# Trimming a repeated semaphore wait in the attention output normalisation, and peeling more turns from the router and shared-expert loops on two engines

A Trainium2 kernel in raw Bass, reviewed for correctness before it was run.

## The reference

~~~python
import numpy as np
import jax
import jax.numpy as jnp
def _softmax(x, axis=-1):
    return jax.nn.softmax(x, axis=axis)
def _gelu(x):
    return jax.nn.gelu(x, approximate=True)
def _silu(x):
    return jax.nn.silu(x)
def _sigmoid(x):
    return jax.nn.sigmoid(x)
def _layernorm(x, axis=-1, eps=1e-05):
    m = jnp.mean(x, axis=axis, keepdims=True)
    v = jnp.var(x, axis=axis, keepdims=True)
    return (x - m) / jnp.sqrt(v + eps)
def _scatter_add(tgt, idx, src, axis=0):
    return tgt.at[idx].add(src)
def _segment_sum(src, seg, n):
    return jax.ops.segment_sum(src, seg, n)
kernel_name = 'mk_xattn_ffn_d1_seqx_r8_f3c8b1'
def setup_inputs(seed: int=0):
    np.random.seed(seed)
    _w = jnp.asarray
    def _rec_inputs():
        import jax
        import jax.numpy as jnp
        _rk = jax.random.key(seed)
        x = -0.0002928 + 1 * jax.random.normal(jax.random.fold_in(_rk, 1), (64, 64, 256), jnp.float32)
        _lenS = 64 - jax.random.randint(jax.random.fold_in(_rk, 7), (64,), 0, max(1, 64 // 4) + 1, jnp.int32)
        _lenS2 = 64 - jax.random.randint(jax.random.fold_in(_rk, 8), (64,), 0, max(1, 64 // 4) + 1, jnp.int32)
        _ctx_2048P = jax.random.normal(jax.random.fold_in(_rk, 11), (64, 16, 256), jnp.float32)
        _ctx_2048c = jax.random.dirichlet(jax.random.fold_in(_rk, 511), 0.3 * jnp.ones((16,), jnp.float32), (64, 64))
        _ctx_2048t = jnp.einsum('bsk,bkd->bsd', _ctx_2048c, _ctx_2048P)
        _ctx_2048t = _ctx_2048t * jax.lax.rsqrt(jnp.mean(jnp.square(_ctx_2048t)) + 1e-12) * 0.953939
        ctx_2048 = -1.39393e-06 + 0.999914 * (_ctx_2048t + 0.3 * jax.random.normal(jax.random.fold_in(_rk, 611), (64, 64, 256), jnp.float32))
        return (x, ctx_2048)
    x, ctx_2048 = _rec_inputs()
    def _L0_xattn_setup():
        import math
        import jax, jax.numpy as jnp
        import numpy as np
        N_HEADS = 8
        CHANNELS = 64
        K_CH = CHANNELS // N_HEADS
        THETA = 10000.0
        def _rope_freqs(length, dim):
            inv_freq = 1.0 / THETA ** (jnp.arange(0, dim, 2, dtype=jnp.float32) / dim)
            f = jnp.arange(length, dtype=jnp.float32)[:, None] * inv_freq[None, :]
            return jnp.concatenate([f, f], axis=-1)
        def _apply_rotary(pos, t):
            half = t.shape[-1] // 2
            rot = jnp.concatenate([-t[..., half:], t[..., :half]], axis=-1)
            return t * jnp.cos(pos) + rot * jnp.sin(pos)
        def _proj(inp, W, b):
            return jnp.einsum('oc,bct->bot', W, inp) + b[None, :, None]
        key = jax.random.key(seed)
        ks = jax.random.split(key, 10)
        B, C, T = (4, CHANNELS, 256)
        bound = math.sqrt(6.0 / (C + C))
        def w(k):
            return jax.random.uniform(k, (C, C), jnp.float32, -bound, bound)
        return {'x': jax.random.normal(ks[0], (B, C, T), jnp.float32), 'c': jax.random.normal(ks[1], (B, C, T), jnp.float32), 'Wq': w(ks[2]), 'bq': jnp.zeros((C,), jnp.float32), 'Wk': w(ks[3]), 'bk': jnp.zeros((C,), jnp.float32), 'Wv': w(ks[4]), 'bv': jnp.zeros((C,), jnp.float32), 'Wo': w(ks[5]), 'bo': jnp.zeros((C,), jnp.float32)}
    _L0_xattn_all = _L0_xattn_setup()
    _L0_xattn_in = {k: v for k, v in _L0_xattn_all.items() if k in ('Wq', 'bq', 'Wk', 'bk', 'Wv', 'bv', 'Wo', 'bo')}
    del _L0_xattn_all
    def _L0_ffn_setup():
        import jax, jax.numpy as jnp
        import numpy as np
        TOPK = 2
        NORM_TOPK = True
        SCALE = 1.0
        EPS = 1e-09
        key = jax.random.key(seed)
        ks = jax.random.split(key, 9)
        h, i, E = (256, 128, 16)
        std = 0.02
        return {'x': jax.random.normal(ks[0], (1, 256, h), jnp.float32), 'Wr': jax.random.normal(ks[1], (E, h), jnp.float32) * std, 'bias': jnp.zeros((E,), jnp.float32), 'Wg': jax.random.normal(ks[2], (E, h, i), jnp.float32) * std, 'Wu': jax.random.normal(ks[3], (E, h, i), jnp.float32) * std, 'Wd': jax.random.normal(ks[4], (E, i, h), jnp.float32) * std, 'sWg': jax.random.normal(ks[5], (h, i), jnp.float32) * std, 'sWu': jax.random.normal(ks[6], (h, i), jnp.float32) * std, 'sWd': jax.random.normal(ks[7], (i, h), jnp.float32) * std}
    _L0_ffn_all = _L0_ffn_setup()
    _L0_ffn_in = {k: v for k, v in _L0_ffn_all.items() if k in ('Wr', 'bias', 'Wg', 'Wu', 'Wd', 'sWg', 'sWu', 'sWd')}
    del _L0_ffn_all
    return {'x': x, 'ctx_2048': ctx_2048, 'L0_xattn_Wq': _L0_xattn_in['Wq'], 'L0_xattn_bq': _L0_xattn_in['bq'], 'L0_xattn_Wk': _L0_xattn_in['Wk'], 'L0_xattn_bk': _L0_xattn_in['bk'], 'L0_xattn_Wv': _L0_xattn_in['Wv'], 'L0_xattn_bv': _L0_xattn_in['bv'], 'L0_xattn_Wo': _L0_xattn_in['Wo'], 'L0_xattn_bo': _L0_xattn_in['bo'], 'L0_ffn_Wr': _L0_ffn_in['Wr'], 'L0_ffn_bias': _L0_ffn_in['bias'], 'L0_ffn_Wg': _L0_ffn_in['Wg'], 'L0_ffn_Wu': _L0_ffn_in['Wu'], 'L0_ffn_Wd': _L0_ffn_in['Wd'], 'L0_ffn_sWg': _L0_ffn_in['sWg'], 'L0_ffn_sWu': _L0_ffn_in['sWu'], 'L0_ffn_sWd': _L0_ffn_in['sWd']}
def reference(x, ctx_2048, L0_xattn_Wq, L0_xattn_bq, L0_xattn_Wk, L0_xattn_bk, L0_xattn_Wv, L0_xattn_bv, L0_xattn_Wo, L0_xattn_bo, L0_ffn_Wr, L0_ffn_bias, L0_ffn_Wg, L0_ffn_Wu, L0_ffn_Wd, L0_ffn_sWg, L0_ffn_sWu, L0_ffn_sWd):
    import jax
    import jax.numpy as jnp
    def _L0_xattn_ref(x, c, Wq, bq, Wk, bk, Wv, bv, Wo, bo):
        import math
        import jax, jax.numpy as jnp
        import numpy as np
        N_HEADS = 8
        CHANNELS = 64
        K_CH = CHANNELS // N_HEADS
        THETA = 10000.0
        def _rope_freqs(length, dim):
            inv_freq = 1.0 / THETA ** (jnp.arange(0, dim, 2, dtype=jnp.float32) / dim)
            f = jnp.arange(length, dtype=jnp.float32)[:, None] * inv_freq[None, :]
            return jnp.concatenate([f, f], axis=-1)
        def _apply_rotary(pos, t):
            half = t.shape[-1] // 2
            rot = jnp.concatenate([-t[..., half:], t[..., :half]], axis=-1)
            return t * jnp.cos(pos) + rot * jnp.sin(pos)
        def _proj(inp, W, b):
            return jnp.einsum('oc,bct->bot', W, inp) + b[None, :, None]
        b, _, t_t = x.shape
        t_s = c.shape[2]
        q_emb = _rope_freqs(t_t, K_CH)
        k_emb = _rope_freqs(t_s, K_CH)
        def split_heads(t):
            return t.reshape(b, N_HEADS, K_CH, t.shape[2]).transpose(0, 1, 3, 2)
        q = split_heads(_proj(x, Wq, bq))
        k = split_heads(_proj(c, Wk, bk))
        v = split_heads(_proj(c, Wv, bv))
        q = _apply_rotary(q_emb, q)
        k = _apply_rotary(k_emb, k)
        scores = jnp.einsum('bhtc,bhsc->bhts', q, k) / math.sqrt(K_CH)
        p_attn = jax.nn.softmax(scores, axis=-1)
        out = jnp.einsum('bhts,bhsc->bhtc', p_attn, v)
        out = out.transpose(0, 1, 3, 2).reshape(b, N_HEADS * K_CH, t_t)
        return _proj(out, Wo, bo)
    def _L0_ffn_ref(x, Wr, bias, Wg, Wu, Wd, sWg, sWu, sWd):
        import jax, jax.numpy as jnp
        import numpy as np
        TOPK = 2
        NORM_TOPK = True
        SCALE = 1.0
        EPS = 1e-09
        b, s, h = x.shape
        E = Wr.shape[0]
        xt = x.reshape(b * s, h)
        logits = xt @ Wr.T + bias
        probs = jax.nn.softmax(logits, axis=-1)
        topk_val, topk_idx = jax.lax.top_k(probs, TOPK)
        if NORM_TOPK:
            w = topk_val / (jnp.sum(topk_val, axis=-1, keepdims=True) + EPS)
        else:
            w = topk_val
        w = w * SCALE
        g = jnp.einsum('th,ehi->tei', xt, Wg)
        u = jnp.einsum('th,ehi->tei', xt, Wu)
        y = jnp.einsum('tei,eih->teh', jax.nn.silu(g) * u, Wd)
        oh = jax.nn.one_hot(topk_idx, E, dtype=x.dtype)
        routed = jnp.einsum('tke,tk,teh->th', oh, w, y)
        shared = jax.nn.silu(xt @ sWg) * (xt @ sWu) @ sWd
        return (routed + shared).reshape(b, s, h)
    x = x + _L0_xattn_ref(_layernorm(x, axis=-1), ctx_2048, L0_xattn_Wq, L0_xattn_bq, L0_xattn_Wk, L0_xattn_bk, L0_xattn_Wv, L0_xattn_bv, L0_xattn_Wo, L0_xattn_bo)
    x = x + _L0_ffn_ref(_layernorm(x, axis=-1), L0_ffn_Wr, L0_ffn_bias, L0_ffn_Wg, L0_ffn_Wu, L0_ffn_Wd, L0_ffn_sWg, L0_ffn_sWu, L0_ffn_sWd)
    return x
_drawn_inputs = setup_inputs
def setup_inputs(seed=0):
    import zlib
    import numpy as np
    out = dict(_drawn_inputs(seed))
    spreads = {'L0_xattn_bq': (0.0, 0.1),
     'L0_xattn_bk': (0.0, 0.676),
     'L0_xattn_bv': (0.0, 0.389),
     'L0_xattn_bo': (0.0, 0.333),
     'L0_ffn_bias': (0.0, 0.8)}
    factors = {'L0_ffn_Wr': 7.57,
     'L0_ffn_Wg': 7.009,
     'L0_ffn_Wu': 6.93,
     'L0_ffn_Wd': 6.93,
     'L0_ffn_sWg': 5.048,
     'L0_ffn_sWu': 4.928,
     'L0_ffn_sWd': 4.959}
    for name, (base, spread) in spreads.items():
        noise = np.random.default_rng([zlib.crc32(name.encode()), seed]).standard_normal(out[name].shape)
        drawn = base * np.exp(spread * noise) if base else spread * noise
        out[name] = jnp.asarray(drawn.astype(out[name].dtype))
    for name, factor in factors.items():
        out[name] = (out[name] * factor).astype(out[name].dtype)
    return out
~~~

## The kernel before

This version passed the check below.

Parts that the change does not touch are left out, as marked.

~~~python
from contextlib import ExitStack
import concourse.bass as bass
from concourse import mybir
ALU = mybir.AluOpType
ACT = mybir.ActivationFunctionType
AX = mybir.AxisListType
F32 = mybir.dt.float32
BF16 = mybir.dt.bfloat16
class Step:
    def __init__(self, r, i=None, turn=4):
        self.r, self.i, self.turn = r, i, turn
    def batch(self, off=0):
        return self.r + off if self.i is None else self.turn * self.i + (self.r + off)
    def pair(self, off=0):
        h = (self.r + off) // 2
        return h if self.i is None else self.turn // 2 * self.i + h
    def mod(self, n, off=0):
        return (self.r + off) % n
    def odd_pair(self, off=0):
        return (self.r + off) // 2 % 2
    def value(self, per_batch, add):
        v = per_batch * self.r + add
# ... lines 23 to 38 left out
def xattn_moe(nc, x, ctx_in, w6, bias6, rope, ident_in, w_router, b_router, w_gu, w_down, shared_gu, shared_down, counts, below, out):
    NB, C, T = 64, 64, 256
    P = 128
    H, D = 8, 8
    NP = NB // 2
    PARTS = 3
    KR = PARTS * PARTS * D
    MROW = 96
    SCALE = float(D) ** -0.5
    EPS = 1e-5
    E, I = 16, 128
    TT = NP
    NS = 80
    ROW = T + 4
    BIG = 1024.0
    slots = nc.dram_tensor("slots", (NS * P, ROW), F32, kind="Internal").ap()
    results = nc.dram_tensor("results", (2 * TT * P, T), F32, kind="Internal").ap()
    SLOTS = PARTS + 2 * PARTS - 1
    scratch = nc.dram_tensor("parts", (NB, SLOTS, C, T), BF16, kind="Internal").ap()
    with ExitStack() as stack:
        def sb(name, shape, dt=F32):
            return stack.enter_context(nc.sbuf_tensor(name, shape, dt))
        def psum(name):
            return stack.enter_context(nc.psum_tensor(name, [P, 512], F32))
        def sem(name):
            return stack.enter_context(nc.semaphore(name))
        X = sb("X", [P, NP, T])
# ... lines 66 to 83 left out
        QK = sb("QK", [P, 8, H, T], BF16)
        Q = [QK[:, i] for i in range(4)]
        K = [QK[:, 4 + i] for i in range(4)]
        M = sb("M", [P, 2, 2 * H])
# ... lines 88 to 90 left out
        V = [wide[:, 1024 * i:1024 * i + 1024].rearrange("p (s b h e) -> p s b h e", s=2, b=2, h=H) for i in range(2)]
        Pr = [sb(f"Pr{i}", [P, 2 * T]) for i in range(H)]
        O = sb("O", [P, 2 * T])
        rden = sb("rden", [P, 16])
        On = [sb(f"On{i}", [P, 2, P]) for i in range(2)]
        OT = sb("OT", [P, T])
# ... lines 97 to 99 left out
        XT = QK[:].bitcast(F32).rearrange("p a h t -> p (a h t)").rearrange("p (c n) -> p c n", c=2)
# ... lines 101 to 179 left out
        s_On = sem("s_On")
        s_BT = sem("s_BT")
        s_BTe = sem("s_BTe")
        s_WO = sem("s_WO")
# ... lines 184 to 231 left out
        FIRST, LAST = -8, 66
        LOOP = (4, 56)
        def steps(eng, step, first=FIRST, loop=LOOP, last=LAST, turn=4):
            for b in range(first, loop[0]):
                step(Step(b, None, turn))
# ... lines 237 to 245 left out
        def _(sp):
# ... lines 247 to 289 left out
            def step(at):
# ... lines 291 to 321 left out
                if at.r % 2 == 1 and at.has(5):
# ... lines 323 to 325 left out
                    dst = scratch.rearrange("(n b) s c t -> n b c s t", b=2)
                    for half in range(2):
                        to = dst[bass.ds(pair, 1), half:half + 1].rearrange("n b c s t -> (n b c) s t")
                        own = parts[C * half:C * half + C, p]
                        sp.dma_start(to[:, 0:2 * PARTS], own.rearrange("p s k t -> p (s k) t")).then_inc(s_ptw[p], 16)
                        sp.dma_start(to[:, 2 * PARTS:SLOTS], own[:, 1, 0:PARTS - 1, :]).then_inc(s_ptw[p], 16)
            steps(sp, step)
            def feed(at):
                if at.has(0, NS):
# ... lines 335 to 342 left out
            sp.wait_ge(s_owner, 1)
            steps(sp, feed, 0, (8, 72), NS, 8)
            for i in range(4):
                sp.wait_ge(s_put[i], 16 * (NS // 4))
            res = results[0:2 * TT * P].rearrange("(k g n p) t -> p g k n t", k=2, n=4, p=P)
            def gather(at):
# ... lines 349 to 354 left out
                if at.has(-1, TT // 4):
# ... lines 356 to 358 left out
                    sp.dma_start(out.rearrange("(g n p) t -> p g n t", n=4, p=P)[:, bass.ds(g, 1)].rearrange("p g n t -> p (g n) t"),
                                 X[:, bass.ds(4 * g, 4), :]).then_inc(s_o[m], 16)
            steps(sp, gather, 0, (2, 8), 9, 2)
            for i in range(2):
                sp.wait_ge(s_o[i], 16 * 4)
        @block.gpsimd
        def _(pool):
# ... lines 366 to 378 left out
            def step(at):
                if at.r % 2 == 0 and at.has(6):
# ... lines 381 to 393 left out
                    nc.gpsimd.tensor_tensor(parts[:, p, :, 2, :], rest[:], parts[:, p, :, 1, :],
                                            ALU.subtract).then_inc(s_pt, 1)
            steps(pool, step)
            ids = rows[:, :, T:T + 1].bitcast(mybir.dt.int32)
            nc.gpsimd.iota(ids, pattern=[[P, TT], [0, 1]], base=0, channel_multiplier=1).then_inc(s_id, 1)
# ... lines 399 to 409 left out
            def put(at):
                if at.has(-3, NS):
# ... lines 412 to 415 left out
                    pool.indirect_dma_start(
# ... lines 417 to 419 left out
                        bounds_check=2 * TT * P - 1, oob_is_err=False).then_inc(s_put[at.mod(4, -3)], 16)
            steps(pool, put, 0, (8, 80), NS + 3, 8)
        @block.scalar
        def _(act):
# ... lines 424 to 429 left out
            def step(at):
                for k in range(H):
# ... lines 432 to 446 left out
                    if k == 6 and at.r % 2 == 0 and at.has(-2):
                        wait(act, s_BT, at.pairs(-2, add=1))
                        wait(act, s_WO, at.pairs(-2))
                        nc.scalar.activation(OT[:], bank_b[:, 0:T], ACT.Copy).then_inc(s_BTe, 1)
            steps(act, step)
            act.wait_ge(s_mv2, NP)
            nc.scalar.activation(std2[:], mv2[:, :, 1], ACT.Sqrt, bias=eps[:, 0:1]).then_inc(s_std2, 1)
            def copies(at):
                if at.has(0, TT):
# ... lines 456 to 461 left out
                    nc.scalar.activation(XT[:, :, bass.ds(P * at.batch(), P)],
                                         tile_bank[at.mod(2)][:, 0:2 * P].rearrange("p (c n) -> p c n", c=2),
                                         ACT.Copy).then_inc(s_xte, 1)
            steps(act, copies, 0, (2, 32), TT, 2)
            act.wait_ge(s_ex, 1)
            nc.scalar.activation(PC[:], PB[:], ACT.Exp).then_inc(s_ex, 1)
            nc.scalar.activation(prob[:, 0, :], prob[:, 1, :], ACT.Exp).then_inc(s_ex, 1)
            def shared_silu(at):
                if at.has(0, 8):
                    wait(act, s_gu, at.value(1, 1))
                    wait(act, s_act, at.value(1, -1))
                    nc.scalar.activation(sg[:, at.mod(2), :], g_bank[at.mod(2)][:], ACT.Silu).then_inc(s_sil, 1)
            steps(act, shared_silu, 0, (2, 8), 8, 2)
            def slot_tile(at):
                if at.has(0, NS):
# ... lines 477 to 492 left out
            act.wait_ge(s_act, 8)
            steps(act, slot_tile, 0, (8, 80), NS + 2, 8)
        @block.vector
        def _(dve):
# ... lines 497 to 512 left out
            def rest_of_stats():
# ... lines 514 to 518 left out
                nc.vector.reciprocal(rstd1[:, 4:NP], std1[:, 4:NP]).then_inc(s_rstd1, 1)
            def products(bank, col, half, done, projected, at):
                wait(dve, projected, at.pairs(6, add=1))
                wait(dve, s_p1, at.pairs(6))
                nc.vector.scalar_tensor_tensor(rc[:, half, :], bank[:, 0:T], bias[:, col:col + 1],
                                               tab[:, 0, :], ALU.add, ALU.mult)
                nc.vector.scalar_tensor_tensor(rs[:, half, :], bank[:, T:2 * T], bias[:, col + 1:col + 2],
                                               tab[:, 1, :], ALU.add, ALU.mult).then_inc(done, 1)
            def step(at):
# ... lines 528 to 534 left out
                for k in range(H):
# ... lines 536 to 539 left out
                        if k == 3:
                            wait(dve, s_st2, at.pairs(-3, add=1))
                        if k == 4:
                            wait(dve, s_mvt, at.pairs(-3, add=1))
                    if at.has(2):
                        c = at.mod(2)
                        wait(dve, s_S, at.value(8, 16 + k + 1))
                        if k == 0:
                            wait(dve, s_msp, at.value(1, 1))
                        nc.vector.tensor_reduce(M[:, c, 2 * k:2 * k + 2],
                                                bank_s[k % 2][:].rearrange("p (a s) -> p a s", a=2),
                                                AX.X, ALU.max).then_inc(s_red, 1)
                    if k == 0 and at.r % 2 == 0 and at.has(6):
                        p = at.odd_pair(6)
                        pair = at.pair(6)
                        dve.wait_ge(s_rstd1, 1 if at.i is None and pair < 4 else 2)
                        wait(dve, s_qp, at.pairs(6, add=-1))
                        nc.vector.tensor_scalar(
                            xn[:, p, :], X[:, bass.ds(pair, 1), :].rearrange("p a t -> p (a t)"),
                            mv1[:, bass.ds(pair, 1), 0:1].rearrange("p a t -> p (a t)"),
                            rstd1[:, bass.ds(pair, 1)], ALU.subtract, ALU.mult).then_inc(s_xn, 1)
                    if k == 0 and at.r % 2 == 1 and at.has(-3):
                        pair = at.pair(-3)
                        xp = X[:, bass.ds(pair, 1), :].rearrange("p a t -> p (a t)")
                        wait(dve, s_WO, at.pairs(-3, add=1))
                        nc.vector.scalar_tensor_tensor(xp, bank_a[:, 0:T], beff[:, 0:1], xp,
                                                       ALU.add, ALU.add).then_inc(s_x2, 1)
                    if k == 2 and at.r % 2 == 1 and at.has(-3):
                        nc.vector.bn_stats(st2[:], X[:, bass.ds(at.pair(-3), 1), :]
                                           .rearrange("p a t -> p (a t)")).then_inc(s_st2, 1)
                    if k == 3 and at.r % 2 == 1 and at.has(-3):
                        nc.vector.bn_aggr(mvt[:], st2[:]).then_inc(s_mvt, 1)
                    if k == 4 and at.r % 2 == 1 and at.has(-3):
                        nc.vector.tensor_copy(mv2[:, bass.ds(at.pair(-3), 1), :]
                                              .rearrange("p a t -> p (a t)"), mvt[:]).then_inc(s_mv2, 1)
                    if k == 1 and at.has(1):
                        m = at.mod(2, 1)
                        bank = (bank_b if at.r % 2 else bank_a)[:].bitcast(BF16)
                        wait(dve, s_TM, at.value(1, 2))
                        v = 16 * ((at.r + 1) // 2)
                        wait(dve, s_mr[m], v if at.i is None else 32 * at.i + v)
                        nc.vector.tensor_copy(Mt[:, m, :], bank[0:4 * H, 0:P]).then_inc(s_tme, 1)
                    if k == 3 and at.r % 2 == 0 and at.has(6):
                        products(bank_b, 0, 0, s_rq, s_qp, at)
                    if k == 4 and at.r % 2 == 0 and at.has(6):
                        products(bank_a, 2, 1, s_rk, s_kp, at)
                    if k == 5 and at.has(-1):
                        o = bank_b[:].rearrange("p (g e) -> p g e", e=32)
                        wait(dve, s_T1, at.value(1, 0))
                        wait(dve, s_On, at.value(1, -1))
                        nc.vector.reciprocal(rden[:], o[:, :, D]).then_inc(s_rc, 1)
                        wait(dve, s_rc, at.value(1, 0))
                        wait(dve, s_BT, at.pairs(-1, add=-1))
                        half = at.mod(2, -1)
                        nc.vector.tensor_tensor(
                            On[at.odd_pair(-1)][:, :, C * half:C * half + C].rearrange("p a (h e) -> p a h e", e=D),
                            o[:, :, 0:D].rearrange("p (a h) e -> p a h e", a=2),
                            rden[:].rearrange("p (a h o) -> p a h o", a=2, o=1).to_broadcast([P, 2, H, D]),
                            ALU.mult).then_inc(s_On, 1)
                if at.i is None and at.r == -8:
                    pass
                if at.i is None and at.r == -4:
                    rest_of_stats()
            steps(dve, step)
            dve.wait_ge(s_std2, 1)
            nc.vector.reciprocal(rstd2[:], std2[:]).then_inc(s_rstd2, 1)
            dve.wait_ge(s_rstd2, 1)
            dve.wait_ge(s_mv2, NP)
            dve.wait_ge(s_wx, 16 * 18)
            def tokens(at):
                if at.has(0, TT):
                    n = at.batch()
                    wait(dve, s_xt, at.value(1, -1))
                    wait(dve, s_xcp, at.value(1, -1))
                    apart(dve)
                    nc.vector.tensor_scalar(
                        xs[:, at.mod(2), :], X[:, bass.ds(n, 1), :].rearrange("p a t -> p (a t)"),
                        mv2[:, bass.ds(n, 1), 0:1].rearrange("p a t -> p (a t)"), rstd2[:, bass.ds(n, 1)],
                        ALU.subtract, ALU.mult).then_inc(s_xs, 1)
                if at.has(-1, TT):
                    wait(dve, s_xte, at.value(1, 0))
                    wait(dve, s_lg, at.value(1, -2))
                    nc.vector.tensor_copy(xTs[at.mod(2, -1)][:], tile_bank[at.mod(2, -1)][:, 0:2 * P]
                                          .rearrange("p (c n) -> p c n", c=2)).then_inc(s_xts, 1)
                if at.has(-2, TT):
                    wait(dve, s_lg, at.value(1, -1))
                    apart(dve)
                    nc.vector.tensor_tensor(LG[:, bass.ds(E * at.batch(-2), E)], logit_bank[at.mod(2, -2)][:, 0:E],
                                            br[:], ALU.add).then_inc(s_lge, 1)
            steps(dve, tokens, 0, (2, 32), TT + 2, 2)
            done = [0]
            def then(ins):
                done[0] += 1
                ins.then_inc(s_rt, 1)
                dve.wait_ge(s_rt, done[0])
            def by_expert(t):
                return t[:].rearrange("p (n e) -> p n e", e=E)
            def over_experts(v):
                return v.rearrange("p (n o) -> p n o", o=1).to_broadcast([P, TT, E])
            def over_tiles(v):
                return v.rearrange("p (o e) -> p o e", o=1).to_broadcast([P, TT, E])
            dve.wait_ge(s_lge, TT)
            number = over_tiles(cnt[:, 0:E])
            for k, oh in enumerate((OH0, OH1)):
                logits = LG if k == 0 else PA
                then(nc.vector.tensor_reduce(m1[:, k, :], by_expert(logits), AX.X, ALU.max))
                then(nc.vector.tensor_tensor(by_expert(GE), by_expert(logits), over_experts(m1[:, k, :]), ALU.is_ge))
                then(nc.vector.tensor_tensor(by_expert(PB), by_expert(GE), number, ALU.mult))
                then(nc.vector.tensor_reduce(ix[:, k, :], by_expert(PB), AX.X, ALU.min))
                then(nc.vector.tensor_tensor(by_expert(oh), number, over_experts(ix[:, k, :]), ALU.is_equal))
                if k == 0:
                    then(nc.vector.scalar_tensor_tensor(PA[:], OH0[:], -3e38, LG[:], ALU.mult, ALU.add))
            nc.vector.tensor_tensor(MM[:], OH0[:], OH1[:], ALU.add).then_inc(s_mm, 1)
            nc.vector.tensor_tensor(prob[:, 1, :], m1[:, 1, :], m1[:, 0, :], ALU.subtract)
            nc.vector.tensor_tensor(by_expert(PB), by_expert(LG), over_experts(m1[:, 0, :]), ALU.subtract).then_inc(s_ex, 1)
            dve.wait_ge(s_pos, 1)
            then(nc.vector.memset(PA[:, 0:E], 0.0))
            then(nc.vector.tensor_copy(PA[:, E:TT * E], all_bank[:, 0:(TT - 1) * E]))
            a, b = PA, GE
            for d in (1, 2, 4, 8, 16):
                nc.vector.tensor_copy(b[:, 0:d * E], a[:, 0:d * E])
                then(nc.vector.tensor_tensor(b[:, d * E:], a[:, d * E:], a[:, 0:(TT - d) * E], ALU.add))
                a, b = b, a
            then(nc.vector.tensor_tensor(nt[:, 0, :], a[:, (TT - 1) * E:], all_bank[:, (TT - 1) * E:TT * E], ALU.add))
            then(nc.vector.tensor_tensor(b[:].rearrange("p (e n) -> p e n", e=E),
                                         nt[:, 0, :].rearrange("p (e o) -> p e o", o=1).to_broadcast([P, E, TT]),
                                         cnt[:, E:E + TT].rearrange("p (o n) -> p o n", o=1).to_broadcast([P, E, TT]),
                                         ALU.is_gt))
            then(nc.vector.tensor_reduce(nt[:, 1, :], b[:].rearrange("p (e n) -> p e n", e=E), AX.X, ALU.add))
            upto = cnt[:, E + TT + NS:].rearrange("p (e f) -> p e f", e=E)
            then(nc.vector.tensor_tensor(b[:, 0:E * E].rearrange("p (e f) -> p e f", e=E), upto,
                                         nt[:, 1, :].rearrange("p (o f) -> p o f", o=1).to_broadcast([P, E, E]), ALU.mult))
            then(nc.vector.tensor_reduce(nt[:, 2, :], b[:, 0:E * E].rearrange("p (e f) -> p e f", e=E), AX.X, ALU.add))
            then(nc.vector.tensor_tensor(nt[:, 3, :], nt[:, 2, :], nt[:, 1, :], ALU.subtract))
            then(nc.vector.tensor_tensor(a[:], a[:], before_bank[:], ALU.add))
            then(nc.vector.tensor_scalar(nt[:, 3, :], nt[:, 3, :], float(P), None, ALU.mult))
            then(nc.vector.tensor_tensor(by_expert(a), by_expert(a), over_tiles(nt[:, 3, :]), ALU.add))
            for k, oh in enumerate((OH0, OH1)):
                then(nc.vector.tensor_tensor(b[:], a[:], oh[:], ALU.mult))
                then(nc.vector.tensor_reduce(slot_f[:, k, :], by_expert(b), AX.X, ALU.add))
            nc.vector.tensor_copy(slot[:], slot_f[:]).then_inc(s_slot, 1)
            big = xg[0:1].rearrange("p a t -> p (a t)")[:, 0:NS * E].rearrange("p (j e) -> p j e", e=E)
            then(nc.vector.tensor_tensor(big, nt[0:1, 2, :].rearrange("p (o e) -> p o e", o=1).to_broadcast([1, NS, E]),
                                         cnt[0:1, E + TT:E + TT + NS].rearrange("p (j o) -> p j o", o=1)
                                         .to_broadcast([1, NS, E]), ALU.is_le))
            then(nc.vector.tensor_reduce(owner_f[:], big, AX.X, ALU.add))
            then(nc.vector.tensor_scalar(owner_f[:], owner_f[:], float(E - 1), None, ALU.min))
            nc.vector.tensor_copy(owner[:], owner_f[:]).then_inc(s_owner, 1)
            dve.wait_ge(s_ex, 3)
            then(nc.vector.tensor_reduce(prob[:, 2, :], by_expert(PC), AX.X, ALU.add))
            then(nc.vector.reciprocal(prob[:, 3, :], prob[:, 2, :]))
            then(nc.vector.tensor_tensor(prob[:, 1, :], prob[:, 0, :], prob[:, 3, :], ALU.mult))
            then(nc.vector.scalar_tensor_tensor(prob[:, 2, :], prob[:, 3, :], 1e-9, prob[:, 1, :], ALU.add, ALU.add))
            then(nc.vector.reciprocal(prob[:, 0, :], prob[:, 2, :]))
            nc.vector.tensor_tensor(gate[:, 0, :], prob[:, 3, :], prob[:, 0, :], ALU.mult)
            then(nc.vector.tensor_tensor(gate[:, 1, :], prob[:, 1, :], prob[:, 0, :], ALU.mult))
            def shared_rest(at):
                if at.has(0, 8):
                    wait(dve, s_sil, at.value(1, 1))
                    wait(dve, s_dn, at.value(1, -1))
                    nc.vector.tensor_tensor(aT[at.mod(2)][:], sg[:, at.mod(2), :], u_bank[at.mod(2)][:],
                                            ALU.mult).then_inc(s_act, 1)
                if at.has(-1, 8):
                    wait(dve, s_dn, at.value(1, 0))
                    apart(dve)
                    for half in range(2):
                        xp = X[:, bass.ds(4 * at.batch(-1) + 2 * half, 2), :]
                        last = nc.vector.tensor_tensor(xp, xp, y_bank[at.mod(2, -1)][half][:]
                                                       .rearrange("p (n t) -> p n t", n=2), ALU.add)
                    last.then_inc(s_sh, 1)
            steps(dve, shared_rest, 0, (2, 8), 9, 2)
            dve.wait_ge(s_sc0, 16 * TT)
            ids = rows[:, :, T:T + 1].bitcast(mybir.dt.int32)
            nc.vector.tensor_scalar(ids, ids, TT * P, None, ALU.add).then_inc(s_id1, 1)
            def slot_products(at):
                if at.has(-1, NS):
                    wait(dve, s_si, at.value(1, 0))
                    wait(dve, s_h, at.value(1, -2))
                    nc.vector.tensor_tensor(ar[at.mod(2, -1)][:], sg[:, at.mod(2, -1), 0:I],
                                            up_bank[at.mod(2, -1)][:, I:2 * I], ALU.mult).then_inc(s_a, 1)
                if at.has(-3, NS):
                    wait(dve, s_d, at.value(1, -2))
                    wait(dve, s_put[at.mod(4, -3)], at.turns(-3, 4, 16))
                    nc.vector.tensor_copy(ys[:, at.mod(4, -3), :], down_bank[at.mod(2, -3)][:, 0:T]).then_inc(s_ye, 1)
            steps(dve, slot_products, 0, (8, 80), NS + 3, 8)
            def combine(at):
                m = at.mod(2)
                wait(dve, s_y[m], at.turns(0, 2, 32, 32))
                apart(dve)
                for n in range(4):
                    for k in range(2):
                        xp = X[:, bass.ds(4 * at.batch() + n, 1), :].rearrange("p a t -> p (a t)")
                        last = nc.vector.scalar_tensor_tensor(
                            xp if k == 1 else half_sum[n], pair_in[:, m, k, n, :],
                            gate[:, k, bass.ds(4 * at.batch() + n, 1)],
                            half_sum[n] if k == 1 else xp, ALU.mult, ALU.add)
                        if k == 0:
                            last.then_inc(s_hs, 1)
                            wait(dve, s_hs, at.value(4, n + 1))
                            apart(dve)
                last.then_inc(s_comb, 1)
            steps(dve, combine, 0, (2, 8), 8, 2)
        @block.tensor
        def _(pe):
            pe.wait_ge(s_wd, 32)
            pe.wait_ge(s_w, 48)
            nc.tensor.matmul(bank_a[:, 0:1], w[:, 5, :], bias[:, 5:6], start=True, stop=True).then_inc(s_bo, 1)
            pe.wait_ge(s_beff, 1)
            def held(at, *waits):
                for sem_, value, most in (waits if at.i is None else waits[:1]):
                    wait(pe, sem_, value, most)
            def values(at, group):
                off = -group
                wait(pe, s_exp, at.value(8, 8 * off + 4 * group + 4))
                if group == 0:
                    wait(pe, s_Ve, at.pairs(0, add=1))
                    wait(pe, s_Oe, at.value(1, -1))
                b = at.mod(2, off)
                for chunk in range(2):
                    for j in range(4):
                        h = 4 * group + j
                        last = nc.tensor.matmul(bank_o[b][32 * j:32 * j + 32, T * group:T * group + T],
                                                V[at.odd_pair(off)][:, chunk, b, h, :],
# ... lines 763 to 765 left out
            def step(at):
                even = at.r % 2 == 0
                for k in range(H):
# ... lines 769 to 825 left out
                            held(at, (s_tme, at.value(1, 2), NB), (s_BTe, at.pairs(-1), NP))
                        for t in range(2):
                            for g in range(2):
                                col = P * (2 * t + g)
                                last = nc.tensor.transpose(bank_b[:, col:col + P],
                                                           O[:, T * g + P * t:T * g + P * t + P], ident[:])
                        last.then_inc(s_T1, 1)
                    if k == 5 and at.has(0):
                        values(at, 0)
                    if even and k == 5 and at.has(2):
                        p = at.odd_pair(2)
                        v = 16 * ((at.r + 2) // 4 + 1)
                        wait(pe, s_cv[p], v if at.i is None else 16 * at.i + v)
                        held(at, (s_rk, at.pairs(6, add=1), NP), (s_tme, at.value(1, 2), NB), (s_x2, at.pairs(0, add=-1), NP))
                        for s in range(2):
                            last = nc.tensor.matmul(bank_a[:, P * s:P * s + P], ctx_v[:, p, P * s:P * s + P],
                                                    w[:, 4, :], start=True, stop=True)
                        last.then_inc(s_vp, 1)
                    if even and k == 6 and at.has(-2):
                        wait(pe, s_On, at.value(1, 0))
                        for t in range(2):
                            last = nc.tensor.transpose(bank_b[:, P * t:P * t + P], On[at.odd_pair(-2)][:, t, :], ident[:])
                        last.then_inc(s_BT, 1)
                    if even and k == 7 and at.has(-2):
                        wait(pe, s_BTe, at.pairs(-2, add=1))
                        held(at, (s_Ve, at.pairs(2, add=1), NP), (s_tme, at.value(1, 2), NB))
                        nc.tensor.matmul(bank_a[:, 0:T], w[:, 5, :], OT[:], start=True, stop=True).then_inc(s_WO, 1)
            pe.wait_ge(s_bo, 2)
            pe.wait_ge(s_zero, 19)
            steps(pe, step)
            pe.wait_ge(s_x2, NP)
            pe.wait_ge(s_On, NB)
            pe.wait_ge(s_BTe, NP)
            pe.wait_ge(s_red, H * NB)
            pe.wait_ge(s_exp, H * NB)
            pe.wait_ge(s_Oe, NB)
            pe.wait_ge(s_wx, 16 * 18)
            def tokens(at):
                if at.has(0, TT):
                    wait(pe, s_xts, at.value(1, -1))
                    wait(pe, s_xs, at.value(1, 1))
                    for c in range(2):
                        last = nc.tensor.transpose(tile_bank[at.mod(2)][:, P * c:P * c + P],
                                                   xs[:, at.mod(2), P * c:P * c + P], ident[:])
                    last.then_inc(s_xt, 1)
                if at.has(-1, TT):
                    wait(pe, s_lge, at.value(1, -2))
                    wait(pe, s_xts, at.value(1, 0))
                    for c in range(2):
                        last = nc.tensor.matmul(logit_bank[at.mod(2, -1)][:, 0:E], xTs[at.mod(2, -1)][:, c, :],
                                                wr[:, c, :], start=(c == 0), stop=(c == 1))
                    last.then_inc(s_lg, 1)
            steps(pe, tokens, 0, (2, 32), TT + 1, 2)
            pe.wait_ge(s_mm, 1)
            pe.wait_ge(s_xts, TT)
            nc.tensor.matmul(before_bank[:], low[:, 0, :], MM[:], start=True, stop=True)
            nc.tensor.matmul(all_bank[:], low[:, 1, :], MM[:], start=True, stop=True).then_inc(s_pos, 1)
            def shared(at):
                if at.has(0, 8):
                    wait(pe, s_act, at.value(1, -1))
                    for bank, col in ((g_bank, 0), (u_bank, I)):
                        for c in range(2):
                            last = nc.tensor.matmul(bank[at.mod(2)][:], sgu[:, c, col:col + I],
                                                    XT[:, c, bass.ds(4 * P * at.batch(), 4 * P)],
                                                    start=(c == 0), stop=(c == 1))
                    last.then_inc(s_gu, 1)
                if at.has(-1, 8):
                    wait(pe, s_sh, at.value(1, -2))
                    wait(pe, s_act, at.value(1, 0))
                    for n in range(4):
                        last = nc.tensor.matmul(y_bank[at.mod(2, -1)][n // 2][:, T * (n % 2):T * (n % 2) + T],
                                                aT[at.mod(2, -1)][:, P * n:P * n + P], sd[:], start=True, stop=True)
                    last.then_inc(s_dn, 1)
            pe.wait_ge(s_xte, TT)
            pe.wait_ge(s_slot, 1)
            steps(pe, shared, 0, (2, 8), 9, 2)
            def slot_tile(at):
                if at.has(0, NS):
                    wait(pe, s_te, at.value(1, -1))
                    wait(pe, s_xg[at.mod(8)], at.turns(0, 8, 16, 16))
                    for c in range(2):
                        last = nc.tensor.transpose(tile_bank[at.mod(2)][:, P * c:P * c + P],
                                                   xg[:, at.mod(8), P * c:P * c + P], ident[:])
                    last.then_inc(s_t, 1)
                if at.has(-1, NS):
                    m = at.mod(2, -1)
                    e = pe.value_load(owner[0:1, bass.ds(at.batch(-1), 1)], min_val=0, max_val=E - 1)
                    wait(pe, s_a, at.value(1, -2))
                    wait(pe, s_te, at.value(1, 0))
                    apart(pe)
                    for c in range(2):
                        last = nc.tensor.matmul(up_bank[m][:, 0:2 * I], xTs[m][:, c, :],
                                                wgu[:, bass.ds(e, 1), c, :].rearrange("p a i -> p (a i)"),
                                                start=(c == 0), stop=(c == 1))
                    last.then_inc(s_g, 1)
                if at.has(-2, NS):
                    m = at.mod(2, -2)
                    wait(pe, s_he, at.value(1, -3))
                    wait(pe, s_a, at.value(1, -1))
                    nc.tensor.transpose(mid_bank[m][:, 0:P], ar[m][:], ident[:]).then_inc(s_h, 1)
                if at.has(-3, NS):
                    m = at.mod(2, -3)
                    e = pe.value_load(owner[0:1, bass.ds(at.batch(-3), 1)], min_val=0, max_val=E - 1)
                    wait(pe, s_ye, at.value(1, -4))
                    wait(pe, s_he, at.value(1, -2))
                    apart(pe)
                    nc.tensor.matmul(down_bank[m][:, 0:T], aT[m][:, 0:P],
                                     wd[:, bass.ds(e, 1), :].rearrange("p a t -> p (a t)"),
                                     start=True, stop=True).then_inc(s_d, 1)
            pe.wait_ge(s_sh, 8)
            pe.wait_ge(s_owner, 1)
            steps(pe, slot_tile, 0, (8, 80), NS + 3, 8)
def kernel(**inputs):
    import numpy as np
    import concourse.bacc as bacc
    from concourse.bass_utils import run_bass_kernel_spmd as run
    H, D, T = 8, 8, 256
    x = np.ascontiguousarray(np.asarray(inputs["x"]).reshape(4096, T))
    ctx = np.ascontiguousarray(np.asarray(inputs["ctx_2048"]).reshape(4096, T))
    def by_channel(a, turn=0):
        v = np.asarray(a).reshape(H, D, *np.asarray(a).shape[1:])
        return np.roll(v, -turn, axis=1).swapaxes(0, 1).reshape(np.asarray(a).shape)
    g = {n: np.asarray(inputs["L0_xattn_" + n]) for n in ("Wq", "Wk", "Wv", "Wo", "bq", "bk", "bv", "bo")}
    w6 = np.stack([by_channel(g["Wq"]).T, by_channel(g["Wq"], 4).T, by_channel(g["Wk"]).T,
                   by_channel(g["Wk"], 4).T, g["Wv"].T, g["Wo"].T], axis=1)
    b6 = np.stack([by_channel(g["bq"]), by_channel(g["bq"], 4), by_channel(g["bk"]), by_channel(g["bk"], 4),
                   g["bo"], g["bv"]], axis=1)
    freq = (1.0 / np.float32(10000.0) ** (np.arange(0, D, 2, dtype=np.float32) / np.float32(D))).astype(np.float32)
    ang = np.arange(T, dtype=np.float32)[None, :] * np.tile(freq, 2)[:, None]
    sign = np.where(np.arange(D) < D // 2, -1.0, 1.0).astype(np.float32)[:, None]
    one = np.stack([np.cos(ang), np.sin(ang) * sign], axis=1).astype(np.float32)
    rope = np.tile(np.repeat(one, H, axis=0), (2, 1, 1))
    arrays = {"x_dram": x, "ctx_dram": ctx, "w6": np.ascontiguousarray(w6),
              "bias6": np.ascontiguousarray(np.tile(b6, (2, 1))), "rope": np.ascontiguousarray(rope),
              "ident_dram": np.eye(128, dtype=np.float32)}
    m = {n: np.asarray(inputs["L0_ffn_" + n]) for n in ("Wr", "bias", "Wg", "Wu", "Wd", "sWg", "sWu", "sWd")}
    E, P = 16, 128
# ... lines 963 to 965 left out
    arrays |= {
        "w_router": np.ascontiguousarray(m["Wr"].T), "b_router": np.tile(m["bias"][None], (P, 1)),
        "w_gu": np.concatenate([m["Wg"], m["Wu"]], axis=2), "w_down": np.ascontiguousarray(m["Wd"]),
        "s_gu": np.concatenate([m["sWg"], m["sWu"]], axis=1), "s_down": np.ascontiguousarray(m["sWd"]),
        "counts": np.tile(counts, (P, 1)), "below": below,
    }
    nc = bacc.Bacc("TRN2", target_bir_lowering=False, num_devices=1)
    args = [nc.dram_tensor(n, a.shape, mybir.dt.from_np(a.dtype), kind="ExternalInput").ap() for n, a in arrays.items()]
    out = nc.dram_tensor("out", (4096, T), F32, kind="ExternalOutput").ap()
# ... lines 975 to 978 left out
~~~

## The change

The vector engine normalises each batch's attention output into a double-buffered tile `On`, one half per batch, and must not overwrite a buffer that the tensor engine is still transposing. One wait on `s_BT` per pair of batches covers both halves, so the wait is now issued only for the first half. The `tokens`, `shared` and `shared_rest` loops on the vector and tensor engines now start their hardware loop at step 4 instead of 2. Two more steps therefore run as straight code with constant wait values and addresses.

~~~diff
--- before.py
+++ after.py
@@ -588,10 +588,11 @@
                         wait(dve, s_T1, at.value(1, 0))
                         wait(dve, s_On, at.value(1, -1))
                         nc.vector.reciprocal(rden[:], o[:, :, D]).then_inc(s_rc, 1)
                         wait(dve, s_rc, at.value(1, 0))
-                        wait(dve, s_BT, at.pairs(-1, add=-1))
                         half = at.mod(2, -1)
+                        if half == 0:
+                            wait(dve, s_BT, at.pairs(-1, add=-1))
                         nc.vector.tensor_tensor(
                             On[at.odd_pair(-1)][:, :, C * half:C * half + C].rearrange("p a (h e) -> p a h e", e=D),
                             o[:, :, 0:D].rearrange("p (a h) e -> p a h e", a=2),
                             rden[:].rearrange("p (a h o) -> p a h o", a=2, o=1).to_broadcast([P, 2, H, D]),
@@ -625,9 +626,9 @@
                     wait(dve, s_lg, at.value(1, -1))
                     apart(dve)
                     nc.vector.tensor_tensor(LG[:, bass.ds(E * at.batch(-2), E)], logit_bank[at.mod(2, -2)][:, 0:E],
                                             br[:], ALU.add).then_inc(s_lge, 1)
-            steps(dve, tokens, 0, (2, 32), TT + 2, 2)
+            steps(dve, tokens, 0, (4, 32), TT + 2, 2)
             done = [0]
             def then(ins):
                 done[0] += 1
                 ins.then_inc(s_rt, 1)
@@ -706,9 +707,9 @@
                         xp = X[:, bass.ds(4 * at.batch(-1) + 2 * half, 2), :]
                         last = nc.vector.tensor_tensor(xp, xp, y_bank[at.mod(2, -1)][half][:]
                                                        .rearrange("p (n t) -> p n t", n=2), ALU.add)
                     last.then_inc(s_sh, 1)
-            steps(dve, shared_rest, 0, (2, 8), 9, 2)
+            steps(dve, shared_rest, 0, (4, 8), 9, 2)
             dve.wait_ge(s_sc0, 16 * TT)
             ids = rows[:, :, T:T + 1].bitcast(mybir.dt.int32)
             nc.vector.tensor_scalar(ids, ids, TT * P, None, ALU.add).then_inc(s_id1, 1)
             def slot_products(at):
@@ -874,9 +875,9 @@
                     for c in range(2):
                         last = nc.tensor.matmul(logit_bank[at.mod(2, -1)][:, 0:E], xTs[at.mod(2, -1)][:, c, :],
                                                 wr[:, c, :], start=(c == 0), stop=(c == 1))
                     last.then_inc(s_lg, 1)
-            steps(pe, tokens, 0, (2, 32), TT + 1, 2)
+            steps(pe, tokens, 0, (4, 32), TT + 1, 2)
             pe.wait_ge(s_mm, 1)
             pe.wait_ge(s_xts, TT)
             nc.tensor.matmul(before_bank[:], low[:, 0, :], MM[:], start=True, stop=True)
             nc.tensor.matmul(all_bank[:], low[:, 1, :], MM[:], start=True, stop=True).then_inc(s_pos, 1)
@@ -897,9 +898,9 @@
                                                 aT[at.mod(2, -1)][:, P * n:P * n + P], sd[:], start=True, stop=True)
                     last.then_inc(s_dn, 1)
             pe.wait_ge(s_xte, TT)
             pe.wait_ge(s_slot, 1)
-            steps(pe, shared, 0, (2, 8), 9, 2)
+            steps(pe, shared, 0, (4, 8), 9, 2)
             def slot_tile(at):
                 if at.has(0, NS):
                     wait(pe, s_te, at.value(1, -1))
                     wait(pe, s_xg[at.mod(8)], at.turns(0, 8, 16, 16))
~~~

## The check

The check is the build for the chip, then a run in the instruction-level simulator with its race detector on. The run must end, and the outputs must be finite and agree with the reference within bounds. The ways it can end:

A. it passes
B. a data race: two accesses to the same memory (SBUF, PSUM or DRAM) that nothing orders, a PSUM bank conflict among them
C. a semaphore race: a wait that different increments can meet, or an increment or clear that is not ordered with a wait and can change what the wait sees
D. deadlock or hang: instructions wait on each other for ever, whether the build finds the cycle, the simulator stops, or the run times out
E. NaN or inf turns up in an output or on the way
F. wrong values: finite, but they differ from the reference by more than the check allows
G. a read of memory that was never written or still holds another tile's data, or an access out of bounds
H. the build refuses the kernel: no space, an operand or instruction that the hardware rules do not allow, or a check of the builder such as low-precision accumulation
I. the chip stops the program with an error

## The review, before the run

**`On` and `s_BT` (vector engine writes, tensor engine reads).** The buffer is `On[at.odd_pair(-1)]`, so pair p reuses the buffer of pair p-2. Its reader is `nc.tensor.transpose(bank_b[:, P * t:P * t + P], On[at.odd_pair(-2)][:, t, :], ident[:])`, which increments `s_BT` once per pair. Writing pair p therefore needs `s_BT >= p-1`.

The `pairs` body is left out. Its other uses, such as `wait(pe, s_BTe, at.pairs(-2, add=1))`, fix its meaning as pair index plus `add`, so `at.pairs(-1, add=-1)` is p-1.

`half = at.mod(2, -1)` is 0 at odd steps. Batch 2p is written at step 2p+1 and batch 2p+1 at step 2p+2. Both steps asked for the same value:
- Step 5 (pair 2, half 0) waits for 1, and step 6 (half 1) also asked for 1.
- Step 3 (pair 1, half 0) needs 0, and so does step 4.

The vector engine executes its stream in order and `s_BT` only rises. The half-0 wait therefore still stands before the half-1 write.

**Across loop edges.** The main loop is `LOOP = (4, 56)` with four steps per turn. Half 1 at residue 0 belongs to the pair opened at residue 3 of the previous turn, or at peeled step 3, where nothing is needed. After the loop, step 56 closes pair 27, whose half 0 was step 55 inside the loop. The last pair, 31, uses steps 63 and 64. No half 1 is reached without its half 0.

**Other duties of the dropped wait.**
- `rden` is still ordered by `wait(dve, s_On, at.value(1, -1))` and `wait(dve, s_rc, at.value(1, 0))`.
- The read of `bank_b` is still ordered by `s_T1`.
- The later transpose into `bank_b` still waits for `s_On`.
- The scalar engine waits for `s_BT` itself.
- The dropped wait concerned a transpose four steps earlier, so it did not guard current bank contents.

**Loop starts 2 to 4.** With `turn=2`, 4 is a multiple of the turn, and parity in `mod(2, ...)` is kept.
- Vector `tokens` covers 0..3 peeled, 4..31 looped and 32..33 tail.
- Tensor `tokens` covers 0..3, 4..31 and 32.
- `shared` and `shared_rest` cover 0..3, 4..7 and 8.

Each batch is still visited once. `s_xs`, `s_xts`, `s_lge`, `s_xt` and `s_lg` still end at 32. `s_gu`, `s_act`, `s_dn` and `s_sh` still end at 8. Final waits such as `dve.wait_ge(s_lge, TT)` and `pe.wait_ge(s_sh, 8)` are met.

Inside the loops every guard remains true: `has(-2, TT)` sees 2..29, and `has(-1, 8)` sees 3..6.

**Engines with different loop starts.** The scalar engine's `copies` and `shared_silu` keep `(2, 32)` and `(2, 8)`. Each engine has its own stream and they meet only through semaphore totals, so unequal peeling cannot shift a value.

**Buffers in the peeled phases.**
- `tile_bank` goes from the tensor engine to the scalar copy (`s_xte`), then the vector copy (`s_xts`), then back.
- `logit_bank` is guarded by `s_lge` at -2.
- `g_bank` and `u_bank` reuse is guarded by `s_act`, which itself follows `s_sil`.
- `aT` is guarded by `s_dn`, and `y_bank` by `s_sh`.

The expressions are unchanged. At b=2 and b=3 they give the constants that the register form gave.

**Build.** Constant `bass.ds` offsets at `batch()`, `batch(-1)` and `batch(-2)` already occurred in heads or tails. No new operand shape appears.

**Numerics and initialisation.** No arithmetic, dtype or buffer size changes.

**Least trust.** The half-1 write of `On` deserves the least trust, because it now rests on a wait one step earlier, sometimes across a loop back edge. The unseen body of `steps` comes next. Existing calls with starts 2, 4 and 8 show it accepts any multiple of the turn, and `copies` with turn 2 uses the same convention.

Chances: A 94%, B 2%, C 1%, D 1%, E 0.3%, F 0.7%, G 0.3%, H 0.5%, I 0.2%.

Forecast: A

## The result

The version passed the check.

## Which parts matter

Each of these was run through the same check:

- the change without its part at lines 592 to 594 (from `wait(dve, s_BT, at.pairs(-1, add=-1))`) of the kernel before: passed the check
- the change without its part at lines 629 to 629 (from `steps(dve, tokens, 0, (2, 32), TT + 2, 2)`) of the kernel before: passed the check
- the change without its part at lines 710 to 710 (from `steps(dve, shared_rest, 0, (2, 8), 9, 2)`) of the kernel before: passed the check

## Why

**The thinned wait.** `On[at.odd_pair(-1)]` alternates by pair, so pair p overwrites what pair p-2 left there. The reader is the transpose from `On[at.odd_pair(-2)][:, t, :]`, which raises `s_BT` once per pair. `wait(dve, s_BT, at.pairs(-1, add=-1))` asks for p-1, which means pairs 0 to p-2 have been read.

Step 2p+1 writes half 0 and step 2p+2 writes half 1, and both used to ask for the same p-1. For pair 2 that is step 5 and step 6, each asking for 1. The vector engine runs its stream in order, and no line shown lowers `s_BT`, so the wait at step 5 still stands at step 6.

The loop edges keep this. With `LOOP = (4, 56)` and four steps per turn, a half 1 at residue 0 follows a half 0 at residue 3 of the turn before. For step 4 the half 0 is peeled step 3, whose value is 0. For step 56 it is looped step 55.

**The other waits around it.** `rden` is still ordered by `s_On` and `s_rc`. The vector read of `bank_b` is still ordered by `wait(dve, s_T1, at.value(1, 0))`.

That last wait probably orders `On` as well. The tensor engine issues the `O` transposes of batch 2p after the `On` transposes of pair p-2, as far as the printed steps show. The Trainium skill page "TensorE: Matmul & The Clock Gate" says matmuls finish in program order. Whether the race detector accepts that route alone was not run.

**The slip that was near.** Guarding with `half == 1` instead would leave the half 0 write at step 2p+1 with only the previous pair's wait, p-2. That covers pairs 0 to p-3, so the reader of pair p-2 would have to be ordered by another route. Besides `s_T1` there is one in the same step: at `k == 0`, `wait(dve, s_WO, at.pairs(-3, add=1))` asks for p. The output projection behind that count waits for `s_BTe`, which the scalar engine raises after its own wait on `s_BT`. By that chain even pair p-1 has been read, so the slip would probably do no harm here. Not run.

**The loop starts.** With `turn=2`, start 4 is two whole turns. `tokens` on the vector engine visits 0–3 peeled, 4–31 in the loop and 32–33 in the tail. On the tensor engine the tail is 32 alone. `shared` and `shared_rest` visit 0–3, 4–7 and 8.

Each batch still occurs once, so the totals asked for by `dve.wait_ge(s_lge, TT)` and `pe.wait_ge(s_sh, 8)` are reached. Buffer choices such as `at.mod(2, -1)` depend only on `at.r`, and an even start keeps `at.r` in step with the batch's parity. A vector `tokens` start that skipped a batch would leave `s_lge` below 32, so that wait could not be met. Not run.

**Engines peeled differently.** The scalar engine keeps `(2, 32)` in `copies` and `(2, 8)` in `shared_silu`. In the printed lines the engines meet only through semaphore totals. The left-out runs bear on this: with the vector `tokens` back at 2 the tensor engine's stayed at 4 and the check passed. The same holds for `shared_rest` at 2 against `shared` at 4.

**What is not settled.** With the wait kept at both halves, the four loop edits passed together. The two tensor-engine loop edits were not left out one at a time. The loop part of `steps` and the bodies of `has` and `wait` are not printed, so their handling of a start at two turns rests on the passing run. No run shows whether the half 0 wait is itself needed.

## On a chip

No run on a chip is shown, so timing and the `PSUM_COLLISION` error that the skill's PSUM page describes stay untested there. Whether the longer straight code pays is also open: the skill page "Advanced Engine Details and Errata" gives a 32 KB instruction cache (128 KB on the tensor engine) in 16 KB lines of 256 instructions, and no count of this kernel's instructions is shown.

## The review in hindsight

The forecast was right. The deciding step was "Both steps asked for the same value", joined to the fact that the vector engine executes in order and `s_BT` only rises. The check of the loop edges, down to steps 55 and 56, closed the one place where order in the source could mislead.

One step was weaker than it was written: "Existing calls with starts 2, 4 and 8 show it accepts any multiple of the turn". In the printed calls, 2 goes with turn 2, 4 with turn 4 and 8 with turn 8. Every printed loop of the kernel before starts at exactly one turn. A start at two turns is new in this change, so those calls could not prove it; only the run does.

The review also passed over other orderings. It used `s_T1` only for the read of `bank_b`, although that wait very likely covers the old reader of `On` too. It did not use the vector engine's `s_WO` wait at odd steps, which follows that reader through `s_BTe`. Noticing either would have made the half 1 write look less precarious.

## What to carry to other kernels

When a wait is dropped because an earlier one covers it, work out both values with numbers, check that the earlier wait runs first in the same engine's stream and that nothing lowers the semaphore between, and follow the pair across each loop edge. When a loop's peel changes, check that the start is a whole number of turns and that every batch is visited once, so that the final totals stay the same. Where engines meet only through semaphore totals, unequal peeling is not in itself a fault, but check that each engine still visits every batch once and in order; every run above had such a mix and passed.
